# A change to a kernel

A Trainium2 kernel in raw Bass. Each change is traced through the code before it is run; then its result is given, and at the end why.

## The inputs

From the reference program:

~~~python
kernel_name = 'mk_adj_preln_d1_adj_256_d006ec'
_drawn_inputs = setup_inputs
def setup_inputs(seed: int = 0):
    np.random.seed(seed)
    _w = jnp.asarray
    def _rec_inputs():
        import jax
        import jax.numpy as jnp
        _gk = jax.random.key(seed)
        x = -0.000929 + 1 * jax.random.normal(jax.random.fold_in(_gk, 1), (8192, 256), jnp.float32)
        _a = jax.random.bernoulli(jax.random.fold_in(_gk, 2), 0.00390625, (8192, 8192))
        _a = jnp.logical_or(_a, jnp.swapaxes(_a, -1, -2))
        _a = jnp.logical_or(_a, jnp.eye(8192, dtype=bool))
        _af = _a.astype(jnp.float32)
        _af = _af * jax.random.uniform(jax.random.fold_in(_gk, 3), (8192, 8192), jnp.float32, 0.05, 1)
        adj = _af
        return x, adj
    x, adj = _rec_inputs()
    def _L0_gnn_setup():
        import jax, jax.numpy as jnp
        import numpy as np
        N = 4096
        IN = 256
        H = 8
        D = 32
        ALPHA = 0.2
        key = jax.random.key(seed)
        ks = jax.random.split(key, 9)
        xav = lambda k, sh: jax.random.normal(k, sh, jnp.float32) * np.float32(np.sqrt(2.0 / (sh[0] + sh[-1])))
        return {'x': jax.random.normal(ks[0], (N, IN), jnp.float32), 'adj_matrix': jax.random.uniform(ks[1], (N, N), jnp.float32), 'W': xav(ks[2], (H * D, IN)), 'We': xav(ks[3], (H, 1)), 'be': jnp.zeros((H,), jnp.float32), 'a_src': xav(ks[4], (H, D)), 'a_dst': xav(ks[5], (H, D)), 'Wr': xav(ks[6], (H * D, IN)), 'br': jnp.zeros((H * D,), jnp.float32)}
    _L0_gnn_all = _L0_gnn_setup()
    _L0_gnn_in = {k: v for k, v in _L0_gnn_all.items() if k in ('W', 'We', 'be', 'a_src', 'a_dst', 'Wr', 'br', )}
    del _L0_gnn_all
    return {
        "x": x,
        "adj": adj,
        "L0_gnn_W": _L0_gnn_in["W"],
        "L0_gnn_We": _L0_gnn_in["We"],
        "L0_gnn_be": _L0_gnn_in["be"],
        "L0_gnn_a_src": _L0_gnn_in["a_src"],
        "L0_gnn_a_dst": _L0_gnn_in["a_dst"],
        "L0_gnn_Wr": _L0_gnn_in["Wr"],
        "L0_gnn_br": _L0_gnn_in["br"],
    }
def setup_inputs(seed=0):
    import zlib
    import numpy as np
    out = dict(_drawn_inputs(seed))
    spreads = {'L0_gnn_be': (0.0, 0.8), 'L0_gnn_br': (0.0, 0.1)}
    factors = {'L0_gnn_We': 4.996, 'L0_gnn_a_src': 3.188}
    for name, (base, spread) in spreads.items():
        noise = np.random.default_rng([zlib.crc32(name.encode()), seed]).standard_normal(out[name].shape)
        drawn = base * np.exp(spread * noise) if base else spread * noise
        out[name] = jnp.asarray(drawn.astype(out[name].dtype))
    for name, factor in factors.items():
        out[name] = (out[name] * factor).astype(out[name].dtype)
    return out
~~~

## The kernel

This version passes the check below. Parts that the changes do not touch are left out, as marked.

~~~python
import concourse.bass as bass
from concourse import mybir
from contextlib import ExitStack
F32 = mybir.dt.float32
BF16 = mybir.dt.bfloat16
I32 = mybir.dt.int32
ALU = mybir.AluOpType
ACT = mybir.ActivationFunctionType
AX = mybir.AxisListType
RMAX = bass.bass_isa.ReduceOp.max
P = 128
N, C = 8192, 256
H, D = 8, 32
CK = C // P
SLOPE = 0.2
EPS = 1e-5
T = N // P
XL = 8
IB = 512
NIB = N // IB
NI = IB // P
NT = NIB * T
OCTS = T // 8
QUAD = 4 * P
HW = D + 3
HX = H * HW + 2 * H
BIG = 2.0 ** 100
TINY = 2.0 ** -70
LO, HI = 1e-30, 1e18
T_TOP, T_DEEP = 20.0, 80.0
LIMIT = 512.0
G = P // D
NS = 3 * H
# ... lines 34 to 36 left out
def gat_layer(nc, x, adj, W, We, be, a_src, a_dst, Wr, br, out):
    ctx = ExitStack()
    with ctx:
        def sb(name, shape, dt=F32):
            return ctx.enter_context(nc.sbuf_tensor(name, shape, dt))
        def sem(name):
            return ctx.enter_context(nc.semaphore(name))
        table_dram = nc.dram_tensor("table_dram", [N, HX], F32).ap()
        plain_dram = nc.dram_tensor("plain_dram", [N, C], F32).ap()
        resid_dram = nc.dram_tensor("resid_dram", [N, C], F32).ap()
        ssrc_dram = nc.dram_tensor("ssrc_dram", [H, N], F32).ap()
        split_dram = nc.dram_tensor("split_dram", [3, H, N], BF16).ap()
# ... lines 49 to 55 left out
        result = sb("result", [P, NI, C])
        sums = sb("sums", [P, 3, IB])
        rsum = sb("rsum", [P, NI * H])
        inlo = sb("inlo", [P, NI * H])
# ... lines 60 to 101 left out
        def part(n):
            used[0] += n
            assert used[0] <= 8192
            return work[:, used[0] - n:used[0]]
# ... lines 106 to 135 left out
        banks = [ctx.enter_context(nc.psum_tensor(f"bank{i}", [P, 512], F32)) for i in range(8)]
        NUM = banks[0:2]
        DEN = banks[2]
        turn_bank = banks[3]
        V = banks[4:8]
# ... lines 141 to 188 left out
        kept = sem("kept")
        v_ready = sem("v_ready")
        e_ready = sem("e_ready")
        p_ready = sem("p_ready")
        p_free = sem("p_free")
# ... lines 194 to 225 left out
        def over_blocks(eng, block):
            block(0, 0, first=True)
            with eng.Fori(0, (NIB - 2) // 2) as two:
                block(two * 2 + 1, 1)
                block(two * 2 + 2, 0)
            block(NIB - 1, 1)
        def if_again(eng, exact_pass):
            eng.wait_ge(flag_ready, 1)
            flag = eng.value_load(again_flag[0:1, 0:1], min_val=0, max_val=1)
            with eng.If(flag == 1):
                exact_pass()
        block_ctx = ctx.enter_context(nc.Block())
        @block_ctx.sync
        def _(sp):
            sp.dma_start(wsb[:, 0], W.rearrange("(o p) k -> p o k", p=P)).then_inc(w_here, 16)
            sp.dma_start(wsb[:, 1], Wr.rearrange("(o p) k -> p o k", p=P)).then_inc(w_here, 16)
            sp.dma_start(acol[:, :, 0], a_dst.rearrange("(o g) d -> (g d) o", o=CK),
                         allow_slow_non_contiguous=True).then_inc(small_here, 16)
            sp.dma_start(acol[:, :, 1], a_src.rearrange("(o g) d -> (g d) o", o=CK),
                         allow_slow_non_contiguous=True).then_inc(small_here, 16)
            sp.dma_start(w_all[:, :], We.rearrange("h a -> a h").partition_broadcast(P)).then_inc(small_here, 16)
            sp.dma_start(w_col[0:H, :], We).then_inc(small_here, 16)
# ... lines 248 to 265 left out
            def load_raw(ib, jq, g, s):
                sp.wait_ge(prepped, g * 4 + (PREP0 - 4))
                sp.dma_start(raw[:, s], adj[bass.ds(ib * IB, IB), bass.ds(jq * QUAD, QUAD)]
                             .rearrange("(n p) j -> p n j", p=P)).then_inc(adj_here[s], 16)
            def load_table(two, u, s):
                sp.wait_ge(p_free, u * 8 + (FREE0 - 12))
                sp.dma_start(table[:, s], table_dram[bass.ds(two * 2 * P, 2 * P), :]
                             .rearrange("(n p) c -> p n c", p=P)).then_inc(table_here[s], 16)
            def load_drow(ib, half):
                sp.dma_start(drow[0:NS, half, :], split_dram[:, :, bass.ds(ib * IB, IB)]
                             .rearrange("k h i -> (k h) i")).then_inc(drow_here[half], 16)
            def load_resid(ib):
                sp.dma_start(resid[:, :, :], resid_dram[bass.ds(ib * IB, IB), :]
                             .rearrange("(n p) c -> p n c", p=P)).then_inc(resid_here, 16)
            def store_result(ib):
                sp.wait_ge(result_ready, ib + 2)
                sp.dma_start(out[bass.ds(ib * IB, IB), :].rearrange("(n p) c -> p n c", p=P),
                             result[:, :, :]).then_inc(out_done, 16)
            def octet(ib, o, last=False):
                q = ib * OCTS + o
                load_table(o * 4, q * 4, 0)
                load_raw(ib, o * 2 + 1, q * 2 + 1, 1)
                load_table(o * 4 + 1, q * 4 + 1, 1)
                load_table(o * 4 + 2, q * 4 + 2, 2)
                if last:
                    load_raw((ib + 1) % NIB, 0, q * 2 + 2, 0)
                else:
                    load_raw(ib, o * 2 + 2, q * 2 + 2, 0)
                load_table(o * 4 + 3, q * 4 + 3, 3)
            def block(ib, half, first=False):
                with sp.Fori(0, OCTS - 1) as o:
                    octet(ib, o)
                if not first:
                    store_result(ib - 1)
                load_resid(ib)
                sp.wait_ge(v_ready, ib * (8 * T) + 19)
                load_drow((ib + 1) % NIB, 1 - half)
                octet(ib, OCTS - 1, last=True)
            load_raw(0, 0, 0, 0)
            sp.wait_ge(split_ready, 1)
# ... lines 306 to 312 left out
            store_result(NIB - 1)
            sp.wait_ge(adj_here[0], (NT // 8 + 1) * 16)
            sp.wait_ge(drow_here[0], (NIB // 2 + 1) * 16)
            sp.wait_ge(out_done, 16 * NIB + 16)
            sp.sem_inc(fast_done, 1)
            def exact_pass():
                sp.wait_ge(fast_done, 1)
# ... lines 320 to 339 left out
        def _(gp):
# ... lines 341 to 371 left out
            def finish(n, here, seen):
                gp.wait_ge(turn_read, n * 5 + 6)
                gp.wait_ge(range_step, n * 5 + 1)
                gp.sem_inc(range_step, 1)
                gp.tensor_scalar(inlo[:, :], rsum[:, :], HI, None, ALU.is_le).then_inc(range_step, 1)
                gp.tensor_scalar(inrange[:, :], rsum[:, :], LO, None, ALU.is_ge).then_inc(range_step, 1)
                gp.wait_ge(range_step, n * 5 + 4)
                gp.tensor_tensor(inrange[:, :], inrange[:, :], inlo[:, :], ALU.mult).then_inc(range_step, 1)
                gp.wait_ge(range_step, n * 5 + 5)
                gp.tensor_tensor(fine[:, :], fine[:, :], inrange[:, :], ALU.mult).then_inc(range_step, 1)
                gp.wait_ge(here, seen)
                gp.tensor_tensor(result[:, :, :], result[:, :, :], resid[:, :, :], ALU.add).then_inc(result_ready, 1)
            def mask(t, at):
                gp.wait_ge(pen_ready, t + 1)
                tile = raw[:, at // 4, :, at % 4 * P:(at % 4 + 1) * P]
                gp.tensor_tensor(tile, tile, pen[:, at % 2], ALU.add).then_inc(masked, 1)
            def eight(t):
                for i in range(8):
                    mask(t + i, i)
            def block(ib, half, first=False):
                eight(ib * T)
                if not first:
                    finish(ib - 1, resid_here, ib * 16)
                with gp.Fori(1, OCTS) as o:
                    eight(ib * T + o * 8)
            over_blocks(gp, block)
            mask(NT, 0)
            mask(NT + 1, 1)
            finish(NIB - 1, resid_here, NIB * 16)
            gp.wait_ge(again_ready, 1)
            gp.partition_all_reduce(again_all[:, :], again[:, :], P, RMAX).then_inc(again_spread, 1)
            def exact_mask(n):
                gp.wait_ge(exact_pen, n + 1)
                tile = raw[:, 0, :, 0:P]
                gp.tensor_tensor(tile, tile, pen[:, 0], ALU.add).then_inc(exact_masked, 1)
            def exact_pass():
                gp.wait_ge(fast_done, 1)
                with gp.Fori(0, NIB) as ib:
                    with gp.Fori(0, T) as t:
                        exact_mask(ib * (2 * T) + t)
                    gp.wait_ge(rowmax_ready, ib + 1)
                    gp.sem_inc(rowmax_spread, 1)
                    for h in range(H):
                        gp.partition_all_reduce(top[:, h, :], rowmax[:, h, :], P, RMAX).then_inc(rowmax_spread, 1)
                    with gp.Fori(0, T) as t:
                        exact_mask(ib * (2 * T) + T + t)
                    finish(ib + NIB, exact_resid, ib * 16 + 16)
            if_again(gp, exact_pass)
        @block_ctx.scalar
        def _(act):
            act.sem_inc(hp_stored, 32)
            act.wait_ge(wT_done, 1)
            for k in range(CK):
# ... lines 425 to 431 left out
            def normal(t, k):
                act.wait_ge(xn_free, t + 1)
                act.wait_ge(norm_ready, 1)
                if isinstance(t, int):
                    row, r, m = xs[:, t, :], rstd[:, t:t + 1], nmr[:, t:t + 1]
                else:
                    row = xs[:, bass.ds(t, 1), :].rearrange("p a c -> p (a c)")
                    r, m = rstd[:, bass.ds(t, 1)], nmr[:, bass.ds(t, 1)]
                nc.scalar.activation(xn[:, k, :], row, ACT.Relu, bias=m, scale=r).then_inc(xn_ready, 1)
            def keep_h(t, k):
                act.wait_ge(proj_read, t + 1)
                act.wait_ge(proj_done, t + 1)
                act.wait_ge(hp_stored, 16 * t + 16)
                nc.scalar.activation(hp[:, k, :], projA[k][:, 0:C + 2 * H], ACT.Copy).then_inc(hp_ready, 1)
            def flipped(t, k):
                act.wait_ge(proj_read, t + 1)
                act.wait_ge(flip_done, t + 1)
                nc.scalar.activation(hnT[:, k], flip[k][:, 0:C].rearrange("p (k i) -> p k i", k=CK),
                                     ACT.Copy).then_inc(hnT_ready, 1)
            def factor(t, k):
                act.wait_ge(tf_ready, t + 1)
                nc.scalar.activation(et[:, k, :], tf[:, k, :], ACT.Exp).then_inc(et_ready, 1)
# ... lines 454 to 467 left out
            act.wait_ge(shift_ready, 1)
            def keep(t, at):
                act.wait_ge(prepped, t + (PREP0 + 1))
                nc.scalar.activation(tbl[:, at, 0, :], V[at][:, :], ACT.Copy, scale=-SLOPE / (1.0 - SLOPE))
                nc.scalar.activation(tbl[:, at, 1, :], V[at][:, :], ACT.Abs, scale=1.0 / (1.0 - SLOPE))\
                  .then_inc(kept, 1)
            def exp(r, k, h, two):
                act.wait_ge(e_ready, r * 8 + (k + 1))
                nc.scalar.activation(ps[:, h, 2 * two:2 * two + 2, :], ps[:, h, 2 * two:2 * two + 2, :], ACT.Exp,
                                     bias=shift[:, h:h + 1], scale=w_scale[:, h:h + 1]).then_inc(p_ready, 1)
            def keep_sums(ib):
                act.wait_ge(p_free, (ib + 1) * (4 * T) + (FREE0 + 9))
                act.wait_ge(sums_turned, ib * 3 + 3)
                nc.scalar.activation(sums[:, 2, :], DEN[:, :], ACT.Copy)
                nc.scalar.activation(sums[:, 0, :], NUM[0][:, :], ACT.Copy)
                nc.scalar.activation(sums[:, 1, :], NUM[1][:, :], ACT.Copy).then_inc(sums_kept, 1)
            def no_exp(r, n):
                act.wait_ge(p_ready, r * 4 + n)
                act.sem_inc(p_ready, 1)
            def round_pair(r, s, old=True, new=True, before=None):
                this, prev = s % 2, (s - 1) % 2
                if new:
                    keep(r + 1, (2 * s + 1) % 4)
                if old:
                    exp(r, 1, 3, prev)
                if before is not None:
                    keep_sums(before)
                if old:
# ... lines 496 to 500 left out
                else:
                    act.sem_inc(p_ready, 3)
                if new:
                    exp(r, 8, 0, this)
# ... lines 505 to 518 left out
                if new:
                    exp(r, 14, 2, this)
            def block(ib, half, first=False):
                for s in range(4):
                    round_pair(ib * T + 2 * s, s, old=not (first and s == 0),
                               before=ib - 1 if s == 1 and not first else None)
                with act.Fori(1, OCTS) as o:
                    for s in range(4):
                        round_pair(ib * T + o * 8 + 2 * s, s)
            keep(0, 0)
            over_blocks(act, block)
            round_pair(NT, 0, new=False)
            keep_sums(NIB - 1)
            def exact_tables(n):
                act.wait_ge(exact_turned, n + 1)
                nc.scalar.activation(tbl[:, 0, 0, :], V[0][:, :], ACT.Copy)
                nc.scalar.activation(tbl[:, 0, 1, :], V[0][:, :], ACT.Abs).then_inc(exact_kept, 1)
            def exact_pass():
                act.wait_ge(fast_done, 1)
                with act.Fori(0, NIB) as ib:
# ... lines 539 to 546 left out
                    act.wait_ge(sums_turned, ib * 3 + (3 * NIB + 3))
                    nc.scalar.activation(sums[:, 2, :], DEN[:, :], ACT.Copy)
                    nc.scalar.activation(sums[:, 0, :], NUM[0][:, :], ACT.Copy)
                    nc.scalar.activation(sums[:, 1, :], NUM[1][:, :], ACT.Copy).then_inc(sums_kept, 1)
            if_again(act, exact_pass)
        @block_ctx.vector
        def _(dve):
            v = nc.vector
            dve.sem_inc(proj_read, 2)
            dve.sem_inc(stored, 16)
            dve.sem_inc(out_done, 16)
            dve.sem_inc(result_ready, 1)
            dve.sem_inc(turn_read, 1)
            dve.sem_inc(masked, MASK0)
            v.memset(fine[:, :], 1.0)
            v.memset(tmax[:, :], -3.0e38)
# ... lines 563 to 628 left out
            def heads(t, k):
                dve.wait_ge(et_ready, t + 1)
                rows = tab[:, k, 0:H * HW].rearrange("p (h d) -> p h d", h=H)
                v.tensor_copy(rows[:, :, D + 1], et[:, k, :])
                v.tensor_tensor(rows[:, :, 0:D], hp[:, k, 0:C].rearrange("p (h d) -> p h d", h=H),
                                et[:, k, :].unsqueeze(2).to_broadcast([P, H, D]), ALU.mult).then_inc(tab_ready, 1)
                dve.wait_ge(tab_ready, t + 1)
                dve.sem_inc(proj_read, 1)
            dve.wait_ge(tab_zero, 1)
            rest(0, 0)
# ... lines 639 to 687 left out
            dve.wait_ge(shift_ready, 1)
            dve.sem_inc(range_step, 1)
            which = [v.value_load(w_neg[0:1, h:h + 1], min_val=0, max_val=1) for h in range(H)]
            def penalise(t, at):
                if at % 4 == 0:
                    dve.wait_ge(adj_here[at // 4], t * 2 + 16 - 8 * (at // 4))
                dve.wait_ge(masked, t + (MASK0 - 1))
                v.tensor_scalar(pen[:, at % 2], raw[:, at // 4, :, at % 4 * P:(at % 4 + 1) * P], 0.0, -BIG,
                                ALU.is_le, ALU.mult).then_inc(pen_ready, 1)
            def score(r, k, h, at, summed, freed=None):
                if freed is not None:
                    dve.wait_ge(p_free, freed)
                dve.wait_ge(v_ready, summed)
                v.scalar_tensor_tensor(ps[:, h, at % 4, :], V[at % 4][:, :],
                                       table[:, at // 2, at % 2, H * HW + h:H * HW + h + 1],
                                       tbl[:, at % 4, bass.ds(which[h], 1), :].rearrange("p a i -> p (a i)"),
                                       ALU.max, ALU.subtract).then_inc(e_ready, 1)
            def turned_sums(ib, step):
                dve.wait_ge(sums_turned, ib * 3 + (step + 4))
                if step == 0:
                    dve.wait_ge(result_ready, ib + 1)
                    den = turn_bank[:, :].rearrange("p (n g x) -> p n x g", n=NI, g=G)[:, :, 0:H // G, :]
                    v.reciprocal(rsum[:, :].rearrange("p (n r g) -> p n r g", r=H // G, g=G), den)\
                     .then_inc(turn_read, 1)
                    return
                r = step - 1
                dve.wait_ge(turn_read, ib * 5 + 2)
                dve.wait_ge(out_done, ib * 16 + 16)
                cols = result[:, :, r * P:(r + 1) * P].rearrange("p n (g d) -> p n g d", d=D)
                acc = turn_bank[:, :].rearrange("p (n g d) -> p n g d", g=G, d=D)
                over = rsum[:, :].rearrange("p (n r g) -> p n r g", r=H // G, g=G)
                for g in (0, 2):
                    v.tensor_tensor(cols[:, :, g:g + 2, :], acc[:, :, g:g + 2, :],
                                    over[:, :, r, (g + 2) % G:(g + 2) % G + 2].unsqueeze(3)
                                    .to_broadcast([P, NI, 2, D]), ALU.mult).then_inc(turn_read, 1)
            def no_score(r, k):
                dve.wait_ge(e_ready, r * 8 + k)
                dve.sem_inc(e_ready, 1)
            def one_round(r, i, one_old=True, two_old=True, new=True, finishing=None, step=None):
                even = i % 2 == 0
                pair = (r - i % 2) * 4 + FREE0
                if new:
                    if even:
                        dve.wait_ge(table_here[i // 2], r * 2 + (16 - 4 * (i // 2)))
                    score(r, 0, 0, i, r * 8 + 7, pair - 4 if even else None)
                else:
                    no_score(r, 0)
                if one_old:
                    score(r, 1, 3, (i - 1) % 8, r * 8 + 6, pair - 2 if not even else None)
                else:
                    no_score(r, 1)
                if step is not None:
                    turned_sums(finishing, step)
                if two_old:
                    score(r, 2, 6, (i - 2) % 8, r * 8 + 8, pair - 6 if even else None)
                else:
                    no_score(r, 2)
                if new:
                    penalise(r + 2, (i + 2) % 8)
                    score(r, 3, 1, i, r * 8 + 9, pair - 4 if even else None)
                else:
                    no_score(r, 3)
                if one_old:
                    score(r, 4, 4, (i - 1) % 8, r * 8 + 10, pair - 2 if not even else None)
                else:
                    no_score(r, 4)
                if two_old:
                    score(r, 5, 7, (i - 2) % 8, r * 8 + 11, pair - 4 if even else None)
                else:
                    no_score(r, 5)
                if new:
                    score(r, 6, 2, i, r * 8 + 12, pair - 4 if even else None)
                else:
                    no_score(r, 6)
                if one_old:
                    score(r, 7, 5, (i - 1) % 8, r * 8 + 13, pair if not even else None)
                else:
                    no_score(r, 7)
            def block(ib, half, first=False):
                for i in range(8):
                    step = i - 4 if i in (4, 5, 6) and not first else None
                    one_round(ib * T + i, i, one_old=not first or i >= 1, two_old=not first or i >= 2,
                              finishing=ib - 1, step=step)
                with dve.Fori(1, OCTS) as o:
                    for i in range(8):
                        one_round(ib * T + o * 8 + i, i)
            penalise(0, 0)
            penalise(1, 1)
            over_blocks(dve, block)
            one_round(NT, 0, new=False)
            one_round(NT + 1, 1, new=False, one_old=False)
            for step in range(3):
                turned_sums(NIB - 1, step)
            dve.wait_ge(result_ready, NIB + 1)
            v.tensor_reduce(worst[:, :], fine[:, :], AX.X, ALU.min).then_inc(fine_step, 1)
            dve.wait_ge(fine_step, 1)
            v.tensor_scalar(again[:, :], worst[:, :], 0.5, None, ALU.is_lt).then_inc(again_ready, 1)
            dve.wait_ge(again_spread, 1)
            v.tensor_copy(again_flag[:, :], again_all[:, :]).then_inc(flag_ready, 1)
            def exact_pass():
                dve.wait_ge(fast_done, 1)
                def tables(n):
                    dve.wait_ge(exact_adj, n * 16 + 16)
                    v.tensor_scalar(pen[:, 0], raw[:, 0, :, 0:P], 0.0, -BIG, ALU.is_le, ALU.mult).then_inc(exact_pen, 1)
                    dve.wait_ge(exact_table, n * 16 + 16)
                    dve.wait_ge(exact_plain, n * 16 + 16)
                    dve.wait_ge(exact_kept, n + 1)
                    v.tensor_scalar(tbl[:, 0, 1, :], tbl[:, 0, 1, :], -1.0, None, ALU.mult).then_inc(exact_minus, 1)
                    dve.wait_ge(exact_minus, n + 1)
                def adj_of(h):
                    return tbl[:, 0, bass.ds(which[h], 1), :].rearrange("p a i -> p (a i)")
                def t_over(h):
                    return table[:, 0, 0, H * HW + H + h:H * HW + H + h + 1]
                dve.sem_inc(exact_used, 1)
                with dve.Fori(0, NIB) as ib:
                    dve.wait_ge(result_ready, ib + (NIB + 1))
                    v.memset(rowmax[:, :, :], -3.0e38).then_inc(rowmax_step, H)
                    dve.sem_inc(exact_free, 1)
                    with dve.Fori(0, T) as t:
                        tables(ib * (2 * T) + t)
# ... lines 808 to 811 left out
                        dve.wait_ge(rowmax_step, (ib * (T + 1) + t) * H + 2 * H)
                        dve.sem_inc(exact_used, 1)
                    dve.sem_inc(rowmax_ready, 1)
                    dve.wait_ge(exact_srow, ib * (16 * H) + 16 * H)
                    for h in range(H):
# ... lines 817 to 828 left out
                    dve.wait_ge(top_step, ib * (4 * H + 1) + 4 * H)
                    dve.sem_inc(top_step, 1)
                    with dve.Fori(0, T) as t:
                        tables(ib * (2 * T) + T + t)
# ... lines 833 to 841 left out
                        dve.wait_ge(edge_free, (ib * T + t) * H + H + 1)
                        dve.sem_inc(exact_used, 1)
                    for step in range(3):
                        turned_sums(ib + NIB, step)
            if_again(dve, exact_pass)
        @block_ctx.tensor
        def _(pe):
            mm = nc.tensor.matmul
            pe.sem_inc(xn_free, 2)
            pe.sem_inc(p_free, FREE0)
            pe.sem_inc(prepped, PREP0)
            pe.sem_inc(sums_turned, 3)
            pe.wait_ge(consts_ready, 2)
            pe.wait_ge(w_here, 32)
# ... lines 856 to 867 left out
            def flip_x(t, k):
                pe.wait_ge(xn_ready, t + 1)
                for c in range(CK):
                    ins = nc.tensor.transpose(flip[k][:, c * P:(c + 1) * P], xn[:, k, c * P:(c + 1) * P], eye[:, :])
                ins.then_inc(flip_done, 1)
            def project(t, k):
                pe.wait_ge(hnT_ready, t + 1)
                pe.sem_inc(xn_free, 1)
                pe.wait_ge(proj_read, t + 1)
                for c in range(CK):
# ... lines 878 to 894 left out
            def clear_sums():
                for bank in (NUM[0], NUM[1], DEN):
                    mm(bank[:, :], zeros[:, 0:P], zeros[:, :], start=True, stop=False, skip_group_check=True)
            def turn_tile(at):
                bank = V[at % 4]
                for c in range(NI):
                    ins = mm(bank[:, c * P:(c + 1) * P], raw[:, at // 4, c, at % 4 * P:(at % 4 + 1) * P], eye[:, :],
                             start=(c == 0), stop=False, is_transpose=True, skip_group_check=True)
                return ins
            def prepare(t, at):
                pe.wait_ge(masked, t + (MASK0 + 1))
                turn_tile(at).then_inc(prepped, 1)
            def add_row(at, h, half):
                for g in range(G):
                    ins = mm(V[at % 4][g * D:(g + 1) * D, :], sel[:, h, :], drow[:, half, :],
                             start=False, stop=False, skip_group_check=True)
                ins.then_inc(v_ready, 1)
            def next_row(r, k, at, h, half):
                pe.wait_ge(e_ready, r * 8 + (k + 1))
                add_row(at % 8, h, half)
            def add_heads(j, one, two=None, fresh=()):
                heads = (one,) if two is None else (one, two)
                for h, u in heads:
                    g = h % G * D
                    mm(NUM[h // G][g:g + D, :], table[:, u, j, h * HW:h * HW + D], ps[:, h, 2 * (u % 2) + j, :],
                       start=(j == 0 and h in fresh), stop=False, skip_group_check=True)
                for h, u in heads:
                    g = (h + 2) % G * D
                    c = h * HW + D + (1 - h // G)
                    ins = mm(DEN[g:g + 2, :], table[:, u, j, c:c + 2], ps[:, h, 2 * (u % 2) + j, :],
                             start=(j == 0 and h in fresh and h < G), stop=False, skip_group_check=True)
                if j == 1:
                    ins.then_inc(p_free, len(heads))
            def turn_sums(ib, step):
                pe.wait_ge(sums_kept, ib + 1)
                pe.wait_ge(turn_read, ib * 5 + max(2 * step, 1))
                of = (2, 0, 1)[step]
                for n in range(NI):
                    ins = nc.tensor.transpose(turn_bank[:, n * P:(n + 1) * P], sums[:, of, n * P:(n + 1) * P], eye[:, :])
                ins.then_inc(sums_turned, 1)
            def sums_plain(r, s, pos, fresh=()):
                this, one, two = s, (s - 1) % 4, (s - 2) % 4
                if pos == 0:
                    pe.wait_ge(p_ready, r * 4 - 2)
                    add_heads(0, (6, two), (1, one), fresh)
                elif pos == 2:
                    add_heads(1, (6, two), (1, one))
                elif pos == 4:
                    pe.wait_ge(p_ready, r * 4)
                    add_heads(0, (7, two), (2, one), fresh)
                elif pos == 6:
                    add_heads(1, (7, two), (2, one))
                elif pos == 8:
                    pe.wait_ge(p_ready, r * 4 + 2)
                    add_heads(0, (3, one), (4, one))
                elif pos == 10:
                    add_heads(1, (3, one), (4, one))
                elif pos == 12:
                    pe.wait_ge(p_ready, r * 4 + 4)
                    add_heads(0, (5, one), (0, this))
                elif pos == 14:
                    add_heads(1, (5, one), (0, this))
            def sums_third(r, s, pos):
                sums_plain(r, s, pos, (6, 7))
            def sums_first(r, s, pos):
                one = (s - 1) % 4
                if pos < 12:
                    sums_plain(r, s, pos)
                elif pos == 12:
                    pe.wait_ge(p_ready, r * 4 + 5)
                    add_heads(0, (5, one), (6, one))
                elif pos == 14:
                    add_heads(1, (5, one), (6, one))
            def sums_second(r, s, pos, before=None):
                this, one, two = s, (s - 1) % 4, (s - 2) % 4
                if pos == 0 and before is not None:
                    pe.wait_ge(p_ready, r * 4 - 1)
                    add_heads(0, (7, two))
                elif pos == 2 and before is not None:
                    add_heads(1, (7, two))
                elif pos == 6:
                    if before is not None:
                        pe.wait_ge(sums_kept, before + 1)
                    pe.wait_ge(p_ready, r * 4 - 2)
                    add_heads(0, (0, one), (1, one), (0, 1))
                elif pos == 8:
                    add_heads(1, (0, one), (1, one))
                elif pos == 9:
                    pe.wait_ge(p_ready, r * 4)
                    add_heads(0, (2, one), None, (2,))
                elif pos == 10:
                    add_heads(1, (2, one))
                elif pos == 11:
                    pe.wait_ge(p_ready, r * 4 + 2)
                    add_heads(0, (3, one), (4, one), (3, 4))
                elif pos == 12:
                    add_heads(1, (3, one), (4, one))
                elif pos == 13:
                    pe.wait_ge(p_ready, r * 4 + 4)
                    add_heads(0, (5, one), (0, this), (5,))
                elif pos == 14:
                    add_heads(1, (5, one), (0, this))
            def no_sums(pos):
                pass
            def no_row(r, n, count=1):
                pe.wait_ge(v_ready, r * 8 + (8 + n))
                pe.sem_inc(v_ready, count)
            def one_round(r, i, half, of_one, of_two, sums, x, finishing=None, step=None):
                pe.wait_ge(kept, r + 1)
                add_row(i, 0, half)
                if of_two is not None:
                    next_row(r - 1, 7, i - 2, 6, of_two)
                else:
                    no_row(r - 1, 7)
                sums(8 * x)
                next_row(r, 0, i, 1, half)
                sums(8 * x + 1)
                if of_one is not None:
                    next_row(r, 1, i - 1, 4, of_one)
                else:
                    no_row(r, 1)
                sums(8 * x + 2)
                if of_two is not None:
                    next_row(r, 2, i - 2, 7, of_two)
                else:
                    no_row(r, 2)
                sums(8 * x + 3)
                next_row(r, 3, i, 2, half)
                sums(8 * x + 4)
                if of_one is not None:
                    next_row(r, 4, i - 1, 5, of_one)
                else:
                    no_row(r, 4)
                sums(8 * x + 5)
                pe.wait_ge(e_ready, r * 8 + 6)
                prepare(r + 2, (i + 2) % 8)
                if step is not None:
                    turn_sums(finishing, step)
                sums(8 * x + 6)
                next_row(r, 6, i, 3, half)
            def two_rounds(r, s, half, sums, finishing=None, steps=(None, None)):
                for x in range(2):
                    one_round(r + x, 2 * s + x, half, half, half, lambda pos: sums(r, s, pos), x, finishing, steps[x])
            def block(ib, half, first=False):
                r, past = ib * T, 1 - half
                if first:
                    one_round(r, 0, half, None, None, no_sums, 0)
                    one_round(r + 1, 1, half, half, None, no_sums, 1)
                    pe.sem_inc(p_free, 9)
                    two_rounds(r + 2, 1, half, sums_second)
                    two_rounds(r + 4, 2, half, sums_third)
                    two_rounds(r + 6, 3, half, sums_plain)
                else:
                    one_round(r, 0, half, past, past, lambda pos: sums_first(r, 0, pos), 0)
                    one_round(r + 1, 1, half, half, past, lambda pos: sums_first(r, 0, pos), 1)
                    one_round(r + 2, 2, half, half, half, lambda pos: sums_second(r + 2, 1, pos, ib - 1), 0)
                    one_round(r + 3, 3, half, half, half, lambda pos: sums_second(r + 2, 1, pos, ib - 1), 1, ib - 1, 0)
                    two_rounds(r + 4, 2, half, sums_third, ib - 1, (1, 2))
                    two_rounds(r + 6, 3, half, sums_plain)
                with pe.Fori(1, OCTS) as o:
                    for s in range(4):
                        two_rounds(ib * T + o * 8 + 2 * s, s, half, sums_plain)
            def block_and_rows(ib, half, first=False):
                pe.wait_ge(drow_here[half], ib * 8 + (16 - 8 * half))
                block(ib, half, first)
            pe.wait_ge(tab_ready, T)
            pe.wait_ge(sel_step, 7)
            clear_sums()
            prepare(0, 0)
            prepare(1, 1)
            pe.sem_inc(v_ready, 6)
            over_blocks(pe, block_and_rows)
            last = 1
            no_row(NT - 1, 6)
            next_row(NT - 1, 7, -2, 6, last)
            no_row(NT, 0)
            for pos in (0, 2, 4):
                sums_first(NT, 0, pos)
            next_row(NT, 1, -1, 4, last)
            next_row(NT, 2, -2, 7, last)
            no_row(NT, 3)
            sums_first(NT, 0, 6)
            next_row(NT, 4, -1, 5, last)
            no_row(NT, 5, 2)
            sums_first(NT, 0, 8)
            next_row(NT, 7, -1, 6, last)
            no_row(NT + 1, 0, 2)
            sums_first(NT, 0, 10)
            next_row(NT + 1, 2, -1, 7, last)
            for pos in (12, 14):
                sums_first(NT, 0, pos)
            sums_second(NT + 2, 1, 0, NIB - 1)
            sums_second(NT + 2, 1, 2, NIB - 1)
            for step in range(3):
                turn_sums(NIB - 1, step)
            def exact_pass():
                pe.wait_ge(fast_done, 1)
                pe.sem_inc(edge_free, 1)
                def turned(n):
                    pe.wait_ge(exact_masked, n + 1)
                    turn_tile(0).then_inc(exact_turned, 1)
                with pe.Fori(0, NIB) as ib:
                    pe.wait_ge(sums_kept, ib + NIB)
                    clear_sums()
                    with pe.Fori(0, T) as t:
                        turned(ib * (2 * T) + t)
                    with pe.Fori(0, T) as t:
                        turned(ib * (2 * T) + T + t)
                        for m in range(H):
                            pe.wait_ge(edge_p, (ib * T + t) * H + m + 1)
                            g = m % G * D
                            mm(NUM[m // G][g:g + D, :], plain[:, m * D:(m + 1) * D], edge,
                               start=False, stop=False, skip_group_check=True)
                            g = (m + 2) % G * D
                            c = 1 - m // G
                            mm(DEN[g:g + 2, :], unit_col[:, c:c + 2], edge,
                               start=False, stop=False, skip_group_check=True).then_inc(edge_free, 1)
                    for step in range(3):
                        turn_sums(ib + NIB, step)
            if_again(pe, exact_pass)
_INS = ['x', 'adj', 'L0_gnn_W', 'L0_gnn_We', 'L0_gnn_be', 'L0_gnn_a_src', 'L0_gnn_a_dst', 'L0_gnn_Wr', 'L0_gnn_br']
_OUTS = [((N, C), 'float32')]
def kernel(**inputs):
    import numpy as _np
    import concourse.bacc as _bacc
    from concourse import mybir as _mybir
    from concourse.bass_utils import run_bass_kernel_spmd as _run
    nc = _bacc.Bacc("TRN2", target_bir_lowering=False, num_devices=1)
    arrays, args = {}, []
    for name in _INS:
        a = _np.ascontiguousarray(inputs[name])
        arrays[f"in_{name}_dram"] = a
        args.append(nc.dram_tensor(f"in_{name}_dram", a.shape, _mybir.dt.from_np(a.dtype), kind="ExternalInput").ap())
    for i, (shape, dtype) in enumerate(_OUTS):
        dt = _mybir.dt.from_np(_np.dtype(dtype))
        args.append(nc.dram_tensor(f"out_{i}_dram", shape, dt, kind="ExternalOutput").ap())
# ... lines 1131 to 1134 left out
~~~

## The check

Each version is built for the chip and then run in the instruction-level simulator with its race detector on. The run must end, and the outputs must be finite and agree with the reference within bounds. A version can fail by a data race, a semaphore race, a deadlock, NaN or inf, wrong values, a read of memory that it has not written, or a refusal by the build. The simulator fills memory that was never written with NaN and refuses most reads of bytes that still belong to an earlier tile.

## Change 1, to the kernel above

~~~diff
--- before.py
+++ after.py
@@ -729,38 +729,38 @@
                 if new:
                     if even:
                         dve.wait_ge(table_here[i // 2], r * 2 + (16 - 4 * (i // 2)))
-                    score(r, 0, 0, i, r * 8 + 7, pair - 4 if even else None)
+                    score(r, 0, 0, i, r * 8 + 1, pair - 4 if even else None)
                 else:
                     no_score(r, 0)
                 if one_old:
-                    score(r, 1, 3, (i - 1) % 8, r * 8 + 6, pair - 2 if not even else None)
+                    score(r, 1, 3, (i - 1) % 8, r * 8 + 2, pair - 2 if not even else None)
                 else:
                     no_score(r, 1)
                 if step is not None:
                     turned_sums(finishing, step)
                 if two_old:
-                    score(r, 2, 6, (i - 2) % 8, r * 8 + 8, pair - 6 if even else None)
+                    score(r, 2, 6, (i - 2) % 8, r * 8 + 3, pair - 6 if even else None)
                 else:
                     no_score(r, 2)
                 if new:
                     penalise(r + 2, (i + 2) % 8)
-                    score(r, 3, 1, i, r * 8 + 9, pair - 4 if even else None)
+                    score(r, 3, 1, i, r * 8 + 4, pair - 4 if even else None)
                 else:
                     no_score(r, 3)
                 if one_old:
-                    score(r, 4, 4, (i - 1) % 8, r * 8 + 10, pair - 2 if not even else None)
+                    score(r, 4, 4, (i - 1) % 8, r * 8 + 5, pair - 2 if not even else None)
                 else:
                     no_score(r, 4)
                 if two_old:
-                    score(r, 5, 7, (i - 2) % 8, r * 8 + 11, pair - 4 if even else None)
+                    score(r, 5, 7, (i - 2) % 8, r * 8 + 6, pair - 4 if even else None)
                 else:
                     no_score(r, 5)
                 if new:
-                    score(r, 6, 2, i, r * 8 + 12, pair - 4 if even else None)
+                    score(r, 6, 2, i, r * 8 + 7, pair - 4 if even else None)
                 else:
                     no_score(r, 6)
                 if one_old:
-                    score(r, 7, 5, (i - 1) % 8, r * 8 + 13, pair if not even else None)
+                    score(r, 7, 5, (i - 1) % 8, r * 8 + 8, pair if not even else None)
                 else:
                     no_score(r, 7)
             def block(ib, half, first=False):
@@ -972,88 +972,88 @@
                     add_heads(0, (7, two))
                 elif pos == 2 and before is not None:
                     add_heads(1, (7, two))
-                elif pos == 6:
+                elif pos == 8:
                     if before is not None:
                         pe.wait_ge(sums_kept, before + 1)
                     pe.wait_ge(p_ready, r * 4 - 2)
                     add_heads(0, (0, one), (1, one), (0, 1))
-                elif pos == 8:
                     add_heads(1, (0, one), (1, one))
-                elif pos == 9:
+                elif pos == 10:
                     pe.wait_ge(p_ready, r * 4)
                     add_heads(0, (2, one), None, (2,))
-                elif pos == 10:
                     add_heads(1, (2, one))
-                elif pos == 11:
+                elif pos == 12:
                     pe.wait_ge(p_ready, r * 4 + 2)
                     add_heads(0, (3, one), (4, one), (3, 4))
-                elif pos == 12:
                     add_heads(1, (3, one), (4, one))
-                elif pos == 13:
+                elif pos == 14:
                     pe.wait_ge(p_ready, r * 4 + 4)
                     add_heads(0, (5, one), (0, this), (5,))
-                elif pos == 14:
                     add_heads(1, (5, one), (0, this))
-            def no_sums(pos):
-                pass
-            def no_row(r, n, count=1):
-                pe.wait_ge(v_ready, r * 8 + (8 + n))
-                pe.sem_inc(v_ready, count)
-            def one_round(r, i, half, of_one, of_two, sums, x, finishing=None, step=None):
+            def no_row(r, n):
+                pe.wait_ge(v_ready, r * 8 + n)
+                pe.sem_inc(v_ready, 1)
+            def one_round(r, i, half, of_one, of_two, late, b, c, d, finishing=None, step=None, begin=False):
                 pe.wait_ge(kept, r + 1)
                 add_row(i, 0, half)
+                if not begin:
+                    pe.wait_ge(e_ready, r * 8 - 2)
+                prepare(r + 1, (i + 1) % 8)
+                if step is not None:
+                    turn_sums(finishing, step)
+                if of_one is not None:
+                    next_row(r - 1, 6, i - 1, 3, of_one)
+                else:
+                    no_row(r, 1)
+                late()
                 if of_two is not None:
                     next_row(r - 1, 7, i - 2, 6, of_two)
                 else:
-                    no_row(r - 1, 7)
-                sums(8 * x)
+                    no_row(r, 2)
+                b()
                 next_row(r, 0, i, 1, half)
-                sums(8 * x + 1)
                 if of_one is not None:
                     next_row(r, 1, i - 1, 4, of_one)
                 else:
-                    no_row(r, 1)
-                sums(8 * x + 2)
+                    no_row(r, 4)
+                c()
                 if of_two is not None:
                     next_row(r, 2, i - 2, 7, of_two)
                 else:
-                    no_row(r, 2)
-                sums(8 * x + 3)
+                    no_row(r, 5)
                 next_row(r, 3, i, 2, half)
-                sums(8 * x + 4)
+                d()
                 if of_one is not None:
                     next_row(r, 4, i - 1, 5, of_one)
                 else:
-                    no_row(r, 4)
-                sums(8 * x + 5)
-                pe.wait_ge(e_ready, r * 8 + 6)
-                prepare(r + 2, (i + 2) % 8)
-                if step is not None:
-                    turn_sums(finishing, step)
-                sums(8 * x + 6)
-                next_row(r, 6, i, 3, half)
-            def two_rounds(r, s, half, sums, finishing=None, steps=(None, None)):
-                for x in range(2):
-                    one_round(r + x, 2 * s + x, half, half, half, lambda pos: sums(r, s, pos), x, finishing, steps[x])
+                    no_row(r, 7)
+            def no_sums():
+                pass
+            def two_rounds(r, s, half, sums, late, of_one, of_two, finishing=None, steps=(None, None)):
+                one_round(r, 2 * s, half, of_one, of_two, late, lambda: sums(r, s, 0), lambda: sums(r, s, 2),
+                          lambda: sums(r, s, 4), finishing, steps[0])
+                one_round(r + 1, 2 * s + 1, half, half, of_two, lambda: sums(r, s, 6), lambda: sums(r, s, 8),
+                          lambda: sums(r, s, 10), lambda: sums(r, s, 12), finishing, steps[1])
             def block(ib, half, first=False):
                 r, past = ib * T, 1 - half
                 if first:
-                    one_round(r, 0, half, None, None, no_sums, 0)
-                    one_round(r + 1, 1, half, half, None, no_sums, 1)
+                    one_round(r, 0, half, None, None, no_sums, no_sums, no_sums, no_sums, begin=True)
+                    one_round(r + 1, 1, half, half, None, no_sums, no_sums, no_sums, no_sums)
                     pe.sem_inc(p_free, 9)
-                    two_rounds(r + 2, 1, half, sums_second)
-                    two_rounds(r + 4, 2, half, sums_third)
-                    two_rounds(r + 6, 3, half, sums_plain)
-                else:
-                    one_round(r, 0, half, past, past, lambda pos: sums_first(r, 0, pos), 0)
-                    one_round(r + 1, 1, half, half, past, lambda pos: sums_first(r, 0, pos), 1)
-                    one_round(r + 2, 2, half, half, half, lambda pos: sums_second(r + 2, 1, pos, ib - 1), 0)
-                    one_round(r + 3, 3, half, half, half, lambda pos: sums_second(r + 2, 1, pos, ib - 1), 1, ib - 1, 0)
-                    two_rounds(r + 4, 2, half, sums_third, ib - 1, (1, 2))
-                    two_rounds(r + 6, 3, half, sums_plain)
+                    two_rounds(r + 2, 1, half, sums_second, no_sums, half, half)
+                    two_rounds(r + 4, 2, half, sums_third, lambda: sums_second(r + 2, 1, 14), half, half)
+                else:
+                    two_rounds(r, 0, half, sums_first, lambda: sums_plain(r - 2, 3, 14), past, past)
+                    two_rounds(r + 2, 1, half, lambda r, s, pos: sums_second(r, s, pos, ib - 1),
+                               lambda: sums_first(r, 0, 14), half, half)
+                    two_rounds(r + 4, 2, half, sums_third, lambda: sums_second(r + 2, 1, 14), half, half,
+                               ib - 1, (0, 1))
+                two_rounds(r + 6, 3, half, sums_plain, lambda: sums_plain(r + 4, 2, 14), half, half,
+                           ib - 1, (None if first else 2, None))
                 with pe.Fori(1, OCTS) as o:
                     for s in range(4):
-                        two_rounds(ib * T + o * 8 + 2 * s, s, half, sums_plain)
+                        at = ib * T + o * 8 + 2 * s
+                        two_rounds(at, s, half, sums_plain, lambda: sums_plain(at - 2, (s - 1) % 4, 14), half, half)
             def block_and_rows(ib, half, first=False):
                 pe.wait_ge(drow_here[half], ib * 8 + (16 - 8 * half))
                 block(ib, half, first)
@@ -1061,27 +1061,29 @@
             pe.wait_ge(sel_step, 7)
             clear_sums()
             prepare(0, 0)
-            prepare(1, 1)
-            pe.sem_inc(v_ready, 6)
             over_blocks(pe, block_and_rows)
             last = 1
-            no_row(NT - 1, 6)
+            no_row(NT, 0)
+            next_row(NT - 1, 6, -1, 3, last)
+            sums_plain(NT - 2, 3, 14)
             next_row(NT - 1, 7, -2, 6, last)
-            no_row(NT, 0)
-            for pos in (0, 2, 4):
-                sums_first(NT, 0, pos)
+            no_row(NT, 3)
+            sums_first(NT, 0, 0)
             next_row(NT, 1, -1, 4, last)
+            sums_first(NT, 0, 2)
             next_row(NT, 2, -2, 7, last)
-            no_row(NT, 3)
+            no_row(NT, 6)
+            sums_first(NT, 0, 4)
+            next_row(NT, 4, -1, 5, last)
+            no_row(NT + 1, 0)
+            no_row(NT + 1, 1)
             sums_first(NT, 0, 6)
-            next_row(NT, 4, -1, 5, last)
-            no_row(NT, 5, 2)
+            next_row(NT, 7, -1, 6, last)
+            no_row(NT + 1, 3)
+            no_row(NT + 1, 4)
             sums_first(NT, 0, 8)
-            next_row(NT, 7, -1, 6, last)
-            no_row(NT + 1, 0, 2)
-            sums_first(NT, 0, 10)
             next_row(NT + 1, 2, -1, 7, last)
-            for pos in (12, 14):
+            for pos in (10, 12, 14):
                 sums_first(NT, 0, pos)
             sums_second(NT + 2, 1, 0, NIB - 1)
             sums_second(NT + 2, 1, 2, NIB - 1)
~~~

### Trace

1. The diff, in order.
- DVE `one_round`: the `v_ready` thresholds of scores k=0..7 become `r*8+1..+8`. `freed` arguments are untouched.
- PE `sums_second`: work moves to pos 8, 10, 12 and 14, touching NUM, DEN, `p_ready`, `sums_kept` and `p_free`.
- `no_row`: waits `r*8+n`, adds 1.
- PE `one_round`: `prepare(r+1)` replaces `prepare(r+2)`, head 3's row moves to the next round, and sums become `late, b, c, d`. It touches the V banks, `prepped` and `turn_bank`.
- `two_rounds`, `block` and Fori: pos 14 of each pair runs in the next pair, and turn steps move to rounds 4, 5 and 6.
- Start: `prepare(1,1)` and the `v_ready` +6 go. Tail: rewritten.

2. Does the row order match the scores? PE round r issues head 0 (tile i) -> `r*8+1`; `next_row(r-1,6,i-1,3)` -> +2; `next_row(r-1,7,i-2,6)` -> +3; head 1 -> +4; head 4 of i-1 -> +5; head 7 of i-2 -> +6; head 2 -> +7; head 5 of i-1 -> +8. DVE scores heads 0,3,6,1,4,7,2,5 on tiles i,i-1,i-2,i,i-1,i-2,i,i-1 with waits +1..+8. Each pairs exactly.

3. Can a row be added to V before the preceding head was scored? Head 3 waits `e_ready >= (r-1)*8+7`, which is k=6, head 2. Head 6 waits `r*8`, k=7, head 5. Heads 1, 4, 7, 2 and 5 wait k=0..4, whose scores are heads 0, 3, 6, 1 and 4. Every addition follows the last read of that bank, so no PSUM collision arises there.

4. `prepare(r+1)` writes V[(i+1)%4], formerly tile r-3. Its last score is head 7 in round r-1, k=5, giving `e_ready = r*8-2`, exactly `pe.wait_ge(e_ready, r * 8 - 2)`. For tile t this is the old threshold `(t-2)*8+6`. Round 0 skips it for V[1], where the old code also prepared tile 1 without it. ACT's rewrite of `tbl[at%4]` waits `prepped`, so it inherits the same guard.

5. Could the later `prepare` starve something? ACT `keep(r+1)` needs `prepare(r+1)`, issued in PE round r after `kept >= r+1`, that is `keep(r)`. The mask of tile r+1 comes from `penalise` in DVE round r-1, after k=2, whose rows PE has already issued. `load_raw` g waits for tile 4g-5, prepared in PE round 4g-6; DVE needs that quad in round 4g-2. No cycle. The second `keep` of `round_pair` is in omitted lines; wherever it sits among that pair's exps, `prepare(r+2)` needs none of those exps: PE up to that point waits `p_ready` at most `r*4`, and the scores it needs wait `p_free` only from earlier pairs.

6. First trip of `v_ready`: add_row 1, `no_row(0,1)` 2, `no_row(0,2)` 3, head 1 gives 4, `no_row(0,4)` 5, `no_row(0,5)` 6, head 2 gives 7, `no_row(0,7)` 8. Round 1: 9, head 3 gives 10, `no_row(1,2)` waits 10 and gives 11, 12, 13, `no_row(1,5)` 14, 15, 16. Each sequencer increment first waits for the full preceding count, so matmul increments cannot mix with it.

7. SP still waits `ib*(8*T)+19` before loading the other `drow` half. Under the new numbering the last row from the past half is head 7 in round r+1, count 8+6=14. Nineteen is late but safe, and it is passed long before SP arrives after `Fori(0, OCTS-1)`.

8. `p_free` accounting. With the initial 9, the first sums_second gives 2+1+2+2=7, total 16 after pair 2; each later pair gives 8, so the count after pair r is `(r+2)*4`. In an even round, `pair-4` means pos 6 of pair r-2 in plain order, or pos 10 in sums_second (1+2+1=4), covering heads 0, 1, 2 and 7. `pair-2` covers 3 and 4; `pair` covers 5 through pos 14. PE reaches pos 10 in odd round r-1, before DVE round r. Pos 14 of pair r-2 runs as `late` in round r, after rows waiting only `e_ready <= r*8-1`; it is needed by k=7 of round r+1. No loop closes.

9. `load_table` u=3 waits FREE0+12: 9+2+1 is reached at pos 10 in PE round 3, and DVE needs it in round 6. Later, 8u-12 is reached in pair 2u-4, two pairs ahead of use.

10. `p_ready`: the readable exps and e_ready order suggest 3,4,5,0,6,1,7,2 per pair, though some lines are omitted. The thresholds -2, 0, +2, +4, +5 and -1 are unchanged. Pos 12 of sums_first waits `r*4+5` after round r+1 slot 7, so the head 6 score (slot 3) is already issued.

11. Are old sums cleared before they are saved? ACT `keep_sums` waits `p_free` base*4+9: sums_first's 8, whose pos 14 is now `late` in round base+2 before pos 0, plus one at pos 2. The next fresh start is pos 8 in round base+3, behind `pe.wait_ge(sums_kept, before + 1)`. Positions 4 and 6 add nothing. PE pos 2 needs no exp behind `keep_sums`, so both sides advance.

12. Turns: PE rounds 4, 5, 6 run steps 0, 1, 2 before row +2; DVE runs them after k=1 of the same rounds. Step 1 waits `turn_read` 5n+2 from DVE round 4, step 2 waits 5n+4 from round 5. GpSimd `finish` needs 5n+6 after masks 0..7; PE round 6 prepares tile 7, already masked. Tile 8 is penalised after step 2 and masked after `finish`, in time for round 7.

13. Lambdas: `at` is bound late but called inside the same iteration; pair s=0 takes `(at-2, 3, 14)`. The inner `lambda r, s, pos` receives its own r. Pos 14 runs once per pair, including across blocks through `sums_plain(r - 2, 3, 14)`.

14. Tail: after NT*8, +1 (no_row), head 3 +2, head 6 +3, +4, head 4 +5, head 7 +6, +7, head 5 +8; then 1, 2, head 6 at 3, 4, 5, head 7 at 6. DVE waits NT: 2,3,5,6,8 and NT+1: 3,6. They match. Tile indices -1 and -2 map to 7 and 6. `prepare(NT)` in round NT-1 serves `keep(NT)`; tile NT+1 is masked but never turned, and no printed reader needs it.

15. No fault was found. The riskiest access is `prepare(r+1)` overwriting the V bank of tile r-3, closed by `pe.wait_ge(e_ready, r * 8 - 2)`. Remaining doubt lies in omitted ACT lines and any unseen wait on `v_ready`. The forecast is a pass.

Verdict before the run: it passes the check (chance of passing: 88 in 100).

### Result

The version passed the check. It also gave the right result on a Trainium2 chip.

## Why change 1 passed

A near version failed with a semaphore race:

~~~text
SemaphoreRace: PE (I-12628) increments semaphore 160:v_ready from 8192 to 8193 and is not ordered after DVE (I-6660)'s wait for it >= 8190, which can be met by PE (I-12604) (incremented it to 8190) and also by this update: on hardware the wait may pass after either.
~~~

From that version to this one:

~~~diff
--- before.py
+++ after.py
@@ -992,6 +992,5 @@
                     add_heads(1, (5, one), (0, this))
             def no_row(r, n):
-                if n > 0:
-                    pe.wait_ge(v_ready, r * 8 + n)
+                pe.wait_ge(v_ready, r * 8 + n)
                 pe.sem_inc(v_ready, 1)
             def one_round(r, i, half, of_one, of_two, late, b, c, d, finishing=None, step=None, begin=False):
~~~

The place most easily broken is the hand-written step of `v_ready` between matmul increments. `no_row` does a sequencer `pe.sem_inc(v_ready, 1)`, and the PSUM page says such an increment waits only for earlier matmuls to be dispatched, not completed. The line that keeps it right is `pe.wait_ge(v_ready, r * 8 + n)`.

The near version skipped that wait for n = 0. With NT = 16 * 64 = 1024, `no_row(NT, 0)` is the step from 8192 to 8193 that the message names. DVE's wait for 8190 is `r * 8 + 6` at r = 1023, the k=5 score of head 7. PE's last `e_ready` wait before that increment is `next_row(r, 4, ...)`, which needs 1023*8+5 and so proves only scores up to k=4. Unguarded, the increment could land while the matmuls for 8190 to 8192 were unfinished and stand in for one of them. With the wait, 8190 has already been reached by its own matmul, so the later update cannot be what meets DVE's wait. The message reports an increment ordered neither after the wait nor after the increments that the wait counted; the skill page supplies why dispatch order is not enough. This version also gave the right result on the chip; a chip run of the near version: not run.

The trace in hindsight. The forecast was right. Step 6 decides it: "Each sequencer increment first waits for the full preceding count". Step 14 counts the tail rows correctly (NT: 2, 3, 5, 6, 8; NT+1: 3, 6) but does not repeat that `no_row(NT, 0)` waits for 8192, the spot the near version broke. Step 15 ranks the V bank overwrite as riskiest; its guard `r * 8 - 2` recounts correctly. Step 10's exp order and step 5's second `keep` rest on left-out lines. The pass settles those doubts and any unseen wait on `v_ready` for the simulator's run; the chip run adds right values.

To carry over. When rows on a matmul-incremented semaphore are renumbered, check that every sequencer `sem_inc` standing in for a missing row is ordered after the full preceding count, as by a wait for it or an explicit drain, or after every wait that it could otherwise meet, including the n = 0 case in the tail.
